# A change to a kernel

A Trainium2 kernel in Tile. Each change is traced through the code before it is run; then its result is given, and at the end why.

## The inputs

From the reference program:

~~~python
kernel_name = 'mk_xattn_ffn_d2_seqx_r4_1a9d7b'
~~~

The reference program's inputs, by name, type and shape:

~~~text
x: float32 [4, 512, 512]
ctx_1024: float32 [4, 512, 256]
L0_xattn_in_proj_w: float32 [512, 256]
L0_xattn_conv_w: float32 [512, 4]
L0_xattn_conv_b: float32 [512]
L0_xattn_x_proj_w: float32 [48, 512]
L0_xattn_dt_proj_w: float32 [512, 16]
L0_xattn_dt_proj_b: float32 [512]
L0_xattn_A_log: float32 [512, 16]
L0_xattn_D: float32 [512]
L0_ffn_gate_weight: float32 [64, 512]
L0_ffn_gate_up_proj: float32 [64, 384, 512]
L0_ffn_down_proj: float32 [64, 512, 192]
L0_ffn_similarity: float32 [64, 64]
L1_xattn_Wq: float32 [512, 2048]
L1_xattn_Wk: float32 [256, 2048]
L1_xattn_Wv: float32 [256, 2048]
L1_xattn_Wo: float32 [2048, 512]
L1_xattn_gq: float32 [128]
L1_xattn_gk: float32 [128]
L1_ffn_w1: float32 [2048, 512]
L1_ffn_w2: float32 [512, 2048]
~~~

## The kernel

This version passes the check below. Parts that the changes do not touch are left out, as marked.

~~~python
from contextlib import ExitStack
import concourse.bass as bass
import concourse.tile as tile
from concourse import mybir
from concourse._compat import with_exitstack
from concourse.masks import make_identity
F32 = mybir.dt.float32
F16 = mybir.dt.float16
BF16 = mybir.dt.bfloat16
I16 = mybir.dt.int16
I32 = mybir.dt.int32
U32 = mybir.dt.uint32
# ... lines 13 to 15 left out
PSUM = bass.MemoryType.PSUM
DRAM = bass.MemoryType.DRAM
P = 128
B, S, DM = 4, 512, 512
NT = B * S // P
NC = DM // P
CTX = 256
EPS = 1e-5
DS, DC, DR = 16, 4, 16
NG = 4
E, TOPK, SEL, FI = 64, 8, 4, 192
# ... lines 27 to 32 left out
ROOM = [next(m for m, end in ROOMS if i < end) for i in range(E)]
BASE = [2 * i + min(i, THREE) for i in range(E + 1)]
ROWS = [sum(ROOM[:i]) for i in range(E + 1)]
NB = BASE[E]
NOV = (B * S * TOPK - (ROOM[-1] - P + 1)) // P
H, HD = 16, 128
HG = 4
KEYS_LATE = [(b, h) for b in (2, 3) for h in range(8, H)]
DH = 2048
RESET = 1e30
MAGIC = 12582912.0
# ... lines 44 to 51 left out
        self.half = pool.tile([P, 1], F32, name="mhalf")
# ... lines 53 to 62 left out
    shape = list(out.shape)
# ... lines 64 to 75 left out
        st = pool.tile([P, 6], F32, name=f"st_{tag}", tag=f"st_{tag}")
# ... lines 77 to 89 left out
    def run(self):
        while self.steps:
            step = min(self.steps, key=lambda x: x[:2])
            self.steps.remove(step)
            self.now, _, f, a = step
            f(*a)
# ... lines 96 to 98 left out
        self.cm, self.x_all, self.dr = cm, x_all, dr
# ... lines 100 to 128 left out
        pt = self.s[t] = self.turned.tile([P, NC, P], F32, name="g_pt", tag="pt")
        for c in range(NC):
            self.nc.tensor.transpose(pt[:, c, :], xn[:, c * P:(c + 1) * P], self.cm.ident)
    def take(self, t):
        if t % 2 == 0:
            self.s["xT"] = self.work.tile([P, NC, 2, P], F32, name="g_xT")
        self.nc.scalar.copy(self.s["xT"][:, :, t % 2, :], self.s.pop(t))
    def logits(self, t):
        nc, xT = self.nc, self.s.pop("xT")
# ... lines 138 to 170 left out
def ssm_phase(ctx, cm, x_all, w, kv, dr):
    tc, nc = cm.tc, cm.nc
    pool = {n: ctx.enter_context(tc.tile_pool(name=f"a_p{n}", bufs=n)) for n in (1, 2, 3, 4, 5, 6)}
    cp = ctx.enter_context(tc.tile_pool(name="a_const", bufs=1))
    small = ctx.enter_context(tc.tile_pool(name="a_small", bufs=2))
    dp = ctx.enter_context(tc.tile_pool(name="a_dram", bufs=1, space=DRAM))
    ps = ctx.enter_context(tc.tile_pool(name="a_ps", bufs=1, space=PSUM))
    py = ctx.enter_context(tc.tile_pool(name="a_py", bufs=1, space=PSUM))
    pda = ctx.enter_context(tc.tile_pool(name="a_pda", bufs=2, space=PSUM))
    KC = CTX // P
    NP = DS // 2
# ... lines 182 to 186 left out
    st = {}
    def load_ctx(b, again=False):
        t = pool[2].tile([P, KC, S + DC - 1], F32, name="ctxb")
        nc.vector.memset(t[:, :, 0:DC - 1], 0.0)
        nc.sync.dma_start(t[:, :, DC - 1:],
                          w["ctxT"][:, b * S:(b + 1) * S].rearrange("(k p) s -> p k s", p=P))
        if again:
            st[b]["ctx"] = t
            return
        st[b] = dict(ctx=t, w=[], u=[], gz=[], delta=[], du=[], bb=[], cb=[],
                     mv=small.tile([P, NC, 2], F32, name="mv"))
# ... lines 198 to 205 left out
    for n, shape in (("conv_w", [P, NC, DC]), ("conv_b", [P, NC]), ("D", [P, NC])):
# ... lines 207 to 212 left out
    for at, rows_ in ((slice(0, DR), slice(0, DR)), (slice(R // 2, R), slice(DR, DR + 2 * DS))):
# ... lines 214 to 221 left out
    half = cp.tile([P, NC], F32, name="half")
# ... lines 223 to 247 left out
            nc.tensor.matmul(pin, winT[:, k, c * P:(c + 1) * P], s["ctx"][:, k, DC - 1:],
                             start=k == 0, stop=k == KC - 1)
# ... lines 250 to 256 left out
        nc.scalar.activation(u, pin, AF.Identity, bias=vecs["conv_b"][:, c:c + 1],
                             scale=vecs["conv_w"][:, c, DC - 1:])
# ... lines 259 to 277 left out
    def turn_fold(c):
        t = wsc.pop(c)
        pt = wsc[c] = pda.tile([P, KC, DC, P], F32, name="pwcv", tag="dA")
# ... lines 281 to 283 left out
    def take_fold(c):
        pt = wsc.pop(c)
# ... lines 286 to 326 left out
    def rows(b, g):
# ... lines 328 to 332 left out
    def dt(b, c):
        pdt = st[b]["pdt"] = ps.tile([P, S], F32, name="pdt", tag="pa")
        nc.tensor.matmul(pdt, dtT[:, c * P:(c + 1) * P], st[b]["xd"][0:DR + 1, :], start=True,
                         stop=True)
    def steps_a(b):
        s = st[b]
        pdt = s.pop("pdt")
        s["e"], s["wt"] = (pool[1].tile([P, S], F32, name=n) for n in ("e", "wt"))
        s["relu"] = pool[5].tile([P, S], F32, name="delta")
        nc.scalar.activation(s["e"], pdt, AF.Abs)
        nc.scalar.activation(s["relu"], pdt, AF.Relu)
        nc.scalar.activation(s["e"], s["e"], AF.Exp, scale=-1.0)
    def steps_ln(b):
        s = st[b]
        nc.scalar.activation(s["wt"], s["e"], AF.Identity, bias=cm.ones[:, 0:1])
# ... lines 348 to 364 stand in the diff
    def load_wv(n):
        g = n // (S // P) % (H // HG)
        cols = slice(g * HG * HD, (g + 1) * HG * HD)
        wvs[n // (S // P)] = t = pool[2].tile([P, KC, HG * HD], F32, name="Wv")
        nc.sync.dma_start(t, w["Wv"][:, cols].rearrange("(k p) e -> p k e", p=P))
    def values(b, n, Wv):
        g, kc = divmod(n, S // P)
        pv = pvs[b, n] = ps.tile([P, HG * HD], F32, name="pv")
        at = slice(DC - 1 + kc * P, DC - 1 + (kc + 1) * P)
        for k in range(KC):
            nc.tensor.matmul(pv, st[b]["ctx"][:, k, at], Wv[:, k, :], start=k == 0,
                             stop=k == KC - 1)
# ... lines 377 to 440 left out
        t = pool[1].tile([P, NC, P], F32, name="yg")
# ... lines 442 to 444 left out
    def ahead(b, s):
# ... lines 446 to 456 left out
            silu_u(b)
        if s == 18:
            project(b)
        if s == 19:
# ... lines 461 to 466 stand in the diff
            silu_gz(b)
        if s == 20 and b + 1 < B:
            load_ctx(b + 1)
        if s == 20 and b + 1 == B:
            load_ctx(0, again=True)
        if s in (26, 28, 30, 31):
            rows(b, (26, 28, 30, 31).index(s))
    def ahead_ends(b, s):
        if s in (16, 28):
# ... lines 476 to 485 stand in the diff
                                                         tag={"sq": "e", "kT": "wt"}[n]),
                key_bank, lambda b: (st[b]["ctx"], DC - 1))
    def key_steps(b, s, ends):
        if b > 0 and ends and s == 0:
            keys.take()
        if b < B - 1:
            for j, at in enumerate((13, 17, 29) if b == 0 else (2, 5, 10, 13, 17, 29)):
                if not ends and s == max(at - 3, 0):
                    keys.load(j, j + 1, pool[2], "k_w")
# ... lines 495 to 544 left out
    rows(0, 0)
    store_fold(2)
    store_fold(3)
    for c in range(NC):
        stats(0, c)
    norm(0)
# ... lines 551 to 557 stand in the diff
    inputs(1)
    load_wcv(1, 0)
    load_wcv(1, 1)
    load_wv(0)
    for g in range(1, DS // NG):
        rows(0, g)
    for q, (b, c, i) in enumerate(seq):
# ... lines 565 to 580 left out
        late = 6 if c == NC - 1 or q < NP else 1
# ... lines 582 to 585 left out
        if i == late:
# ... lines 587 to 589 left out
        if q % 2:
            values((b + 1) % B, q % SL // 2, wvs[q // 8])
        elif q > 0:
            take_values(*last)
# ... lines 594 to 602 stand in the diff
    sums(len(seq) - 1)
    take_values(*last)
    keys.take()
    keys.evict()
    keys.squares()
    keys.take()
    result(B - 1, NC - 1)
def bmid(ap, n):
    return ap.unsqueeze(1).to_broadcast([ap.shape[0], n, ap.shape[1]])
@with_exitstack
def moe_phase(ctx, cm, x_all, w, kv, dr, out):
    tc, nc = cm.tc, cm.nc
    keep = ctx.enter_context(tc.tile_pool(name="b_keep", bufs=1))
    dp = ctx.enter_context(tc.tile_pool(name="b_dram", bufs=1, space=DRAM))
    y_dram = dp.tile([ROWS[E], DM], F32, name="y_dram")
    z_dram = dp.tile([NOV * P, DM], F32, name="z_dram")
    r = dict(wk=keep.tile([P, NT, TOPK], F32, name="wk"),
             pos=keep.tile([P, NT, TOPK], I32, name="pos"),
             tok=keep.tile([P, 3, E], I32, name="tok"),
             widx=keep.tile([P, E], I32, name="widx"),
             nov=keep.tile([E, 1], F32, name="nov"),
# ... lines 624 to 642 stand in the diff
    for t in range(NT):
        for k in range(TOPK):
            combine_slot(cm, gp, x_all, y_dram, wk, pos, t, k)
def combine_slot(cm, pool, x_all, y_dram, wk, pos, t, k):
    nc = cm.nc
    yg = gather(nc, pool, "yg", DM, y_dram[:, :], pos[:, t, k:k + 1])
# ... lines 649 to 655 stand in the diff
    ps = ctx.enter_context(tc.tile_pool(name="r_ps", bufs=1, space=PSUM))
    pt2 = ctx.enter_context(tc.tile_pool(name="r_pt", bufs=2, space=PSUM))
    pl1 = ctx.enter_context(tc.tile_pool(name="r_pl", bufs=1, space=PSUM))
    vec, gp, act, pe = nc.vector, nc.gpsimd, nc.scalar, nc.tensor
    plan = Plan()
    LOW, SL = 11, TOPK
    HALF = NT // 2
# ... lines 663 to 670 stand in the diff
        f = c[name] = cp.tile(list(t.shape), dtype, name=name)
        act.copy(f, t)
    def ones():
        c["ones"] = cp.tile([P, P], F16, name="ones16")
        gp.memset(c["ones"], 1.0)
        c["onesb"] = cp.tile([1, P], BF16, name="onesb")
        gp.memset(c["onesb"], 1.0)
        cast(cm.ident, "ident", F16)
    def likes():
# ... lines 680 to 686 stand in the diff
        gp.affine_select(out=t, in_=cm.ones, pattern=[[1, P]], compare_op=ALU.is_gt, fill=0.0,
                         base=0, channel_multiplier=-1)
        plan.at(plan.now + 5, cast, t, "before", F16)
    def lanes():
        c["lanes"] = cp.tile([E, P], F16, name="lanes")
        act.copy(c["lanes"], c["lane"][0:E, :].to_broadcast([E, P]))
    def rows_16():
        c["col"] = iota([P, 3, E, 2], "col", [[1, 3], [16, E], [0, 2]], dtype=I16)
    def lanes_16():
        c["lin"] = iota([P, P, 2], "lin", [[1, P], [0, 2]], dtype=I16)
    for time, f, *a in ((3, ones), (8, likes), (10, made, "e", [P, E], [[1, E]]),
                        (11, made, "lane", [P, 1], [[0, 1]], 1),
                        (12, made, "tok", [P, NT], [[P, NT]], 1), (14, before),
                        (15, made, "bias", [1, HALF, E], [[0, HALF], [1 << LOW, E]], 0, BF16),
                        (20, lanes), (25, rows_16), (33, lanes_16)):
        plan.at(time, f, *a)
    sim = cp.tile([E, E], F32, name="sim")
# ... lines 704 to 710 stand in the diff
    def count(t):
        if t == 0:
            c["prow"] = small_psum([E, 2 * E])
        pe.matmul(c["prow"], c["ones"][:, 0:E], m48[:, t].rearrange("p a e -> p (a e)"),
                  start=t == 0, stop=t == NT - 1)
        h, i = divmod(t, HALF)
        if i == 0:
            c["mT", h] = ps.tile([E, HALF, P], F16, name=f"pm{h}", tag=f"big{h}")
        pe.transpose(c["mT", h][:, i, :], m48[:, t, 0, :], c["ident"])
# ... lines 720 to 762 left out
    def ranks(h):
        pr = c["rank", h] = ps.tile([P, HALF, E], F32, name=f"pr{h}", tag=f"big{h}")
# ... lines 765 to 777 left out
        at = slice(h * HALF, (h + 1) * HALF)
# ... lines 779 to 785 left out
        at = slice(h * HALF, (h + 1) * HALF)
# ... lines 787 to 802 left out
        act.activation(ot, ol, AF.Copy, scale=c["tok"][:, t:t + 1])
# ... lines 804 to 822 left out
        ks = cp.tile([E, E], F32, name="keys")
# ... lines 824 to 827 left out
        c["at"] = cp.tile([E, E], F16, name="at")
        vec.tensor_scalar(c["at"], c["e"][0:E, :], place, None, ALU.is_equal)
# ... lines 830 to 832 left out
        rows = cp.tile([P, E], F32, name="rows")
# ... lines 834 to 847 left out
    PACE = 2.7
    for t in range(NT):
        at = PACE * t
# ... lines 851 to 855 left out
        at = PACE * (t | 1) + t % 2
# ... lines 857 to 860 left out
    T = PACE * (NT - 1) + 10.6
# ... lines 862 to 878 left out
class Keys:
    KC = CTX // P
    KB = S // P
    def __init__(self, cm, w, kv, small, row, psum, ctx, direct=None):
        self.cm, self.nc, self.w, self.kv = cm, cm.nc, w, kv
        self.small, self.row, self.psum, self.ctx, self.direct = small, row, psum, ctx, direct
        self.wk = {}
        self.pk = self.sq = self.pss = None
    def load(self, h0, h1, pool, tag):
        t = pool.tile([P, self.KC, (h1 - h0) * HD], F32, name="k_w", tag=tag)
        for h in range(h0, h1, HG):
            cols = slice(h * HD, min(h + HG, h1) * HD)
            self.nc.sync.dma_start(t[:, :, cols.start - h0 * HD:cols.stop - h0 * HD],
                                   self.w["Wk"][:, cols].rearrange("(k p) e -> p k e", p=P))
        for h in range(h0, h1):
            self.wk[h] = t[:, :, (h - h0) * HD:(h - h0 + 1) * HD]
    def task(self, b, h):
        ctx, at = self.ctx(b)
        pk = self.psum([HD, S], "pk")
        for k in range(self.KC):
            self.nc.tensor.matmul(pk, self.wk[h][:, k, :], ctx[:, k, at:at + S], start=k == 0,
                                  stop=k == self.KC - 1)
        self.pk = b, h, pk
    def evict(self):
        if self.pk is None:
            return
        b, h, pk = self.pk
        sq, kT = self.row("sq"), self.row("kT")
        self.nc.scalar.activation(sq, pk, AF.Square)
        self.nc.scalar.activation(kT, pk, AF.Copy, scale=self.cm.gkq)
        self.nc.sync.dma_start(self.kv["k"][b, h], kT)
        self.pk, self.sq = None, (b * H + h, sq)
    def squares(self):
        if self.sq is None:
            return
        i, sq = self.sq
        pss = self.psum([P, self.KB], "kpss")
        for j in range(self.KB):
            self.nc.tensor.matmul(pss[:, j:j + 1], sq[:, j * P:(j + 1) * P], self.cm.ones[:, 0:1],
                                  start=True, stop=True)
        self.sq, self.pss = None, (i, pss)
    def take(self):
        if self.pss is None:
            return
        i, pss = self.pss
        if self.direct is None:
            ms = self.small.tile([P, self.KB], F32, name="k_ms")
        else:
            ms, self.direct = self.direct[:, 0:self.KB], self.direct[:, self.KB:]
        self.nc.scalar.activation(ms, pss, AF.Copy, bias=EPS, scale=1.0 / HD)
        if self.direct is None:
            self.nc.sync.dma_start(self.kv["ms"][:, i * self.KB:(i + 1) * self.KB], ms)
        self.pss = None
def gather(nc, pool, name, width, table, index):
    n = index.shape[0]
    t = pool.tile([P, width], F32, name=name)
    nc.gpsimd.indirect_dma_start(out=t[0:n, :], out_offset=None, in_=table,
                                 in_offset=bass.IndirectOffsetOnAxis(ap=index, axis=0))
    return t
class Expert:
    def __init__(self, cm, wp, sp, yp, ps, pg, po, w, xn_dram):
        self.cm, self.nc = cm, cm.nc
        self.wp, self.sp, self.yp, self.ps, self.pg, self.po = wp, sp, yp, ps, pg, po
        self.w, self.xn_dram = w, xn_dram
    def load(self, widx, toks):
        s = {}
        self.load_rows(s, toks)
        self.load_weights(s, widx)
        return s
# ... lines 948 to 957 left out
    def turn_x(self, s, j):
# ... lines 959 to 961 left out
        if j == 0:
            s["xT"] = self.sp.tile([P, NC, 3 * P], F32, name="xT")
        n = s["n"][j]
        pt = self.ps.tile([P, NC, P], F32, name="pt")
# ... lines 966 to 990 left out
    def down(self, s, outs):
        nc, n, h, wd, W = self.nc, s["n"], s["h"], s["wd"], DM // 2
        rows = [slice(j * P, j * P + m) for j, m in enumerate(n)]
        halves = slice(0, FL), slice(FL, P)
        narrow = len(n) == 3 and n[2] <= P // 2
        wide = n[:2] if narrow else n
        pos = [self.po.tile([P, DM], F32, name="po") for _ in n]
# ... lines 998 to 1006 left out
        for j, m in enumerate(wide):
            half = halves[j % 2]
# ... lines 1009 to 1021 left out
class Experts:
    def __init__(self, cm, w, dr, y_dram, r, wp):
        self.cm, self.w, self.dr, self.y_dram, self.r, self.wp = cm, w, dr, y_dram, r, wp
        self.st = [{} for _ in range(E)]
        self.ex = Expert(cm, wp, None, None, None, None, None, w, dr["xn"])
    def load_weights(self, i):
        if i < E:
            self.ex.load_weights(self.st[i], self.r["widx"][:, i:i + 1])
    def load_rows(self, i):
        if i < E:
# ... lines 1032 to 1041 stand in the diff
        ex.yp = ctx.enter_context(tc.tile_pool(name="e_y", bufs=3))
        ex.ps = ctx.enter_context(tc.tile_pool(name="e_ps", bufs=2, space=PSUM))
        ex.pg = ctx.enter_context(tc.tile_pool(name="e_pg", bufs=3, space=PSUM))
# ... lines 1045 to 1055 stand in the diff
            self.load_rows(i + 2)
            self.load_weights(i + 2)
            keys.take()
            for m in range(3):
                if 1 <= i <= E:
                    ex.gate_up(st[i - 1], m)
                if i < E:
                    ex.turn_x(st[i], m)
            if i >= 2 and key_list:
                key_list.pop(0)()
# ... lines 1066 to 1097 stand in the diff
    c = {}
    codes, chosen = r["codes"], r["chosen"]
    wt = r["weights"] = pool.tile([P, NT, E], F32, name="wt")
    tmp = pool.tile([P, NT, E], F32, name="slot_tmp")
    LOW = 11
    top = pool.tile([P, NT, TOPK], F32, name="slot_top")
    def rooms():
        place, room, nov = r["place"], r["room"], r["nov"]
        t = pool.tile([E, 1], F32, name="s_t")
        for n, (less, end) in enumerate(LESS):
# ... lines 1108 to 1115 left out
        first = c["first"] = pool.tile([E, 1], F32, name="s_first")
        for n, (less, end) in enumerate(LESS):
# ... lines 1118 to 1122 left out
        gp.iota(i, pattern=[[0, 1]], base=0, channel_multiplier=1 << LOW)
# ... lines 1124 to 1128 left out
    def many():
        pp = ps.tile([1, 1], F32, name="pmany", tag="pt")
        pe.matmul(pp, r["nov"], cm.ones[0:E, 0:1], start=True, stop=True)
        vec.tensor_copy(r["many"], pp)
# ... lines 1133 to 1139 left out
    def load():
        nc.sync.dma_start(wt, dr["z"][:, :, 0, 0:E].rearrange("t p e -> p t e"))
# ... lines 1142 to 1150 left out
    def remap(q):
        at = slice(q * NC, (q + 1) * NC)
        pt = ps.tile([E, NC, P], F32, name="pwT", tag="pt")
# ... lines 1154 to 1161 left out
    def inside(n):
# ... lines 1163 to 1167 left out
            vec.tensor_tensor(codes, codes, bmid(c["first"], NT), ALU.add)
# ... lines 1169 to 1180 left out
            vec.tensor_reduce(r["wk"][:, :, k:k + 1], tmp, AX.X, ALU.add)
# ... lines 1182 to 1184 left out
        vec.tensor_tensor(r["wk"], r["wk"], f, ALU.mult)
        vec.tensor_scalar(f, top, -1.0, 0.0, ALU.add, ALU.max)
        vec.tensor_copy(r["pos"], f)
    KB = S // P
    late = {b * H + h for b, h in KEYS_LATE}
# ... lines 1190 to 1196 left out
    def key_norms(step):
# ... lines 1198 to 1205 left out
        else:
            a0, a1 = (step - 2) * P, min((step - 1) * P, n)
            pt = ps.tile([P, P], F32, name="kpt", tag="pt")
            pe.transpose(pt[0:a1 - a0, :], c["rk"][:, a0:a1], cm.ident)
            rows = pool.tile([P, P], F32, name="krows")
# ... lines 1211 to 1218 left out
    calls = [(load,), (rooms,), (many,), (row, "limit"), (row, "first"), (weigh, 0), (weigh, 1)]
# ... lines 1220 to 1225 left out
def rest(ctx, cm, x_all, w, xn_dram, z_dram, r, many):
    tc, nc = cm.tc, cm.nc
    vec, gp = nc.vector, nc.gpsimd
    cp = ctx.enter_context(tc.tile_pool(name="o_const", bufs=1))
    p2 = ctx.enter_context(tc.tile_pool(name="o_p2", bufs=2))
    shape = [P, NT, TOPK]
    def iota(shape, name, pattern, mult=0, dtype=F32):
        t = cp.tile(shape, I32, name=f"o_{name}_i")
        gp.iota(t, pattern=pattern, base=0, channel_multiplier=mult)
        f = cp.tile(shape, dtype, name=f"o_{name}")
        vec.tensor_copy(f, t)
        return f
# ... lines 1238 to 1245 left out
    with tc.tile_pool(name="o_ps", bufs=1, space=PSUM) as ps:
# ... lines 1247 to 1297 left out
        pos = cp.tile(shape, I32, name="o_pos")
# ... lines 1299 to 1319 left out
        done = cp.tile([E, NOV], F32, name="o_done")
# ... lines 1321 to 1323 left out
        rows = cp.tile([P, NOV], F32, name="o_rows")
# ... lines 1325 to 1331 left out
    wp = ctx.enter_context(tc.tile_pool(name="o_w", bufs=1))
    ps = ctx.enter_context(tc.tile_pool(name="o_eps", bufs=1, space=PSUM))
    pg = ctx.enter_context(tc.tile_pool(name="o_pg", bufs=3, space=PSUM))
    ex = Expert(cm, wp, wp, wp, ps, pg, ps, w, xn_dram)
    with tc.For_i(0, many, 1) as i:
        at = wp.tile([P, 2], I32, name="o_at")
        vec.tensor_copy(at[:, 0:1], tok[:, bass.ds(i, 1)])
        vec.tensor_copy(at[:, 1:2], widx[:, bass.ds(i, 1)])
        s = ex.load(at[:, 1:2], [at[:, 0:1]])
        ex.turn_x(s, 0)
        for m in range(3):
            ex.gate_up(s, m)
        ex.down(s, [z_dram[bass.ds(i * P, P), :]])
    combine(cm, x_all, z_dram, wo, pos)
class Ternary:
    def __init__(self, cm, keep, w):
        self.cm, self.w = cm, w
# ... lines 1349 to 1368 stand in the diff
                ready.append(load(*loads.pop(0)))
        def add(n, c):
            fetch()
            nc.vector.tensor_reduce(self.part[n][:, c:c + 1], ready.pop(0), AX.X, ALU.add,
                                    apply_absolute_value=True)
        def mean(n):
            one = pool.tile([P, 1], F32, name="wone")
            nc.vector.tensor_reduce(one, self.part[n], AX.X, ALU.add)
            pm = ps.tile([P, 1], F32, name="pm", tag="pt")
            nc.tensor.matmul(pm, cm.ones, one, start=True, stop=True)
            nc.vector.tensor_scalar(self.mean[n], pm, 1.0 / (DM * DH), EPS, ALU.mult, ALU.max)
            nc.vector.reciprocal(self.ws[n], self.mean[n])
        def round_(n, c):
            fetch()
# ... lines 1383 to 1400 stand in the diff
    pmm = ctx.enter_context(tc.tile_pool(name="c_pmm", bufs=3, space=PSUM))
    psc = ctx.enter_context(tc.tile_pool(name="c_psc", bufs=2, space=PSUM))
    ptr = ctx.enter_context(tc.tile_pool(name="c_ptr", bufs=2, space=PSUM))
    pav = ctx.enter_context(tc.tile_pool(name="c_pav", bufs=1, space=PSUM))
    W4 = HG * HD
    KB = S // P
    NG4 = H // HG
    half = pool[1].tile([P, HG], F32, name="half")
    nc.vector.memset(half, -0.5)
    groups = [(b, g) for b in range(B) for g in range(NG4)]
    heads = [(b, g, h) for b, g in groups for h in range(HG)]
    xnTs, st = {}, {}
# ... lines 1413 to 1422 stand in the diff
            nc.vector.scalar_tensor_tensor(x_all[:, t, :], yg, wk[:, t, k:k + 1], x_all[:, t, :],
                                           ALU.mult, ALU.add)
    def stats(t, name):
        sts = small.tile([P, 6], F32, name=f"st_{name}")
        nc.vector.bn_stats(sts, x_all[:, t, :])
        mv = small.tile([P, 2], F32, name=f"mv_{name}")
        nc.vector.bn_aggr(mv, sts)
        ve = small.tile([P, 1], F32, name=f"ve_{name}")
        nc.gpsimd.tensor_scalar(ve, mv[:, 1:2], EPS, None, ALU.add)
        rstd = small.tile([P, 1], F32, name=f"rstd_{name}")
        nc.gpsimd.tensor_tensor(rstd, ve, half[:, 0:1], ALU.pow)
        st[name, t] = mv, rstd
# ... lines 1435 to 1439 left out
    def turn_x(t):
        xn = st.pop(("c", t))
        pt = ptr.tile([P, NC, P], F32, name="pt")
# ... lines 1443 to 1446 left out
    def load_q(j):
        if j < len(groups):
            b, g = groups[j]
            s = st[b, g] = {}
            s["Wq"] = pool[2].tile([P, NC, W4], F32, name="Wq")
            nc.sync.dma_start(s["Wq"], w["Wq"][:, g * W4:(g + 1) * W4].rearrange(
                "(c p) e -> p c e", p=P))
# ... lines 1454 to 1458 left out
    def load_kv(n):
        if n < len(heads):
            b, g, h = heads[n]
            kT = pool[3].tile([HD, S], F32, name="kT")
            nc.sync.dma_start(kT, kv["k"][b, g * HG + h])
            rk = pool[2].tile([HD, S], F32, name="rk")
            first = (b * H + g * HG + h) * KB
            r = kv["r"][first:first + KB, :].rearrange("n p -> (n p)")
            nc.sync.dma_start(rk, r.unsqueeze(0).to_broadcast([HD, S]))
            vs[n] = pool[4].tile([P, KB, HD], F32, name="v")
            nc.sync.dma_start(vs[n], kv["v"][b, g, :, :, h * HD:(h + 1) * HD])
            ks[n] = kT, rk
    def norm_k(n):
        if n < len(heads):
            kT, rk = ks[n]
# ... lines 1474 to 1496 left out
    def turn_q(b, g, i):
        s = st[b, g]
        if i == 0:
            s["qT"] = pool[2].tile([HD, HG, S], F32, name="qT")
        qn = s.pop("q")
        pt = ptr.tile([P, HG, P], F32, name="pqt", tag="pt")
# ... lines 1503 to 1507 left out
        pscore = psc.tile([P, S], F32, name="psc")
        nc.tensor.matmul(pscore, st[b, g]["qT"][:, h, i * P:(i + 1) * P], ks[n],
                         start=True, stop=True)
# ... lines 1511 to 1514 left out
        nc.scalar.activation(e, pscore, AF.Exp, bias=mx, accum_out=tot)
        es[n, i] = e, tot
# ... lines 1517 to 1520 left out
    def turn(n, i):
        if i == 0:
            eTs[n] = pool[1].tile([P, KB, S], F32, name="eT")
        e, _ = es.pop((n, i))
        pt = ptr.tile([P, KB, P], F32, name="pet", tag="pt")
# ... lines 1526 to 1528 left out
    def values(n):
        po = pav.tile([HD, S], F32, name="po")
        eT, v = eTs.pop(n), vs.pop(n)
        for kc in range(KB):
            nc.tensor.matmul(po, v[:, kc, :], eT[:, kc, :], start=kc == 0, stop=kc == KB - 1)
        oTs[n] = pool[7].tile([HD, S], F32, name="oT")
# ... lines 1535 to 1545 left out
    NH = DH // P
    CH = 512
    w1 = tern.out[0].rearrange("p (c o) -> p c o", c=NC)
    w2 = tern.out[1].rearrange("p (k o) -> p k o", k=NH)
    ff = {}
    def scales(mx, wm, name):
# ... lines 1552 to 1555 left out
        de = small.tile([P, 1], F32, name=f"de{name}")
        nc.vector.tensor_scalar(de, mx, 1.0 / 127.0, wm, ALU.mult, ALU.mult)
        return sc, de
    def turn_b(qT, q, n, name):
        pt = ptr.tile([P, n, P], BF16, name=f"pt{name}", tag="pt")
# ... lines 1561 to 1563 left out
    def ffn_x(t):
        xn = normed(t, "d")
        mx = small.tile([P, 1], F32, name="mxa")
        nc.vector.tensor_reduce(mx, xn, AX.X, ALU.max, apply_absolute_value=True)
        ff[t] = scales(mx, tern.mean[0], "a")
    def ffn_xq(t):
        sc, de = ff.pop(t)
        xq = pool[1].tile([P, DM], BF16, name="xq")
        quantize(nc, xq, st.pop(("d", t)), sc)
        ff[t] = de, xq
    def ffn_xT(t):
        de, xq = ff.pop(t)
# ... lines 1576 to 1592 stand in the diff
                                apply_absolute_value=True)
    def ffn_h(t):
        hid, hmx = ff.pop(t)
# ... lines 1596 to 1602 stand in the diff
        at = slice(n * CH, (n + 1) * CH)
        quantize(nc, hq[:, at], hid[:, at], sc)
# ... lines 1605 to 1621 stand in the diff
        nc.sync.dma_start(out[t * P:(t + 1) * P, :], ff.pop(t))
    front, back = {}, {}
    def put(where, u, f, *a):
        where.setdefault(u, []).append((f, *a))
    last = len(groups) - 1
    for n, (b, g, h) in enumerate(heads):
        j = n // HG
        u = n * KB
# ... lines 1630 to 1643 left out
        at = n % H
        if b + 1 < B:
# ... lines 1646 to 1648 left out
            if 0 <= 3 * (at - 1) < NC * TOPK:
                put(back, u + 2, fetch, min(3, NC * TOPK - 3 * (at - 1)))
            if at >= 11 and at < 15:
                t = (b + 1) * NC + at - 11
                put(back, u + 1, stats, t, "c")
                put(back, u + 3, normed, t, "c")
                put(front, u + 4, turn_x, t)
        if b > 0 and h == 1:
            t = (b - 1) * NC + g
            put(back, u + 2, stats, t, "d")
# ... lines 1659 to 1702 stand in the diff
        later(end, stats, i, "c")
        later(end + 2.5, normed, i, "c")
        later(end + 3, turn_x, i)
        for g, t in ((0, end + 4), (1, end + 9)):
            later(t, queries, 0, g, i)
            later(t + 5.5, norm_q, 0, g)
            later(t + 8, scale_q, 0, g)
            later(t + 8.5, turn_q, 0, g, i)
        later(end + 14, scores, 0, i)
        if i < KB - 1:
# ... lines 1713 to 1745 stand in the diff
            scores(n, i)
        if i == 2:
            values(n - 1)
        turn(*divmod(u - 2, KB))
        do(front, u)
        if n < len(heads):
            weights(*divmod(u - 1, KB))
        do(back, u)
# ... lines 1754 to 1762 stand in the diff
        take_projected(last, i)
        stats(t0 + i, "d")
    for i in range(2):
        project(last, i, psc, "psc")
    for i in range(2):
        first(i)
    ffn_x(t0)
    ffn_xq(t0)
    ffn_xT(t0)
# ... lines 1772 to 1785 stand in the diff
            ffn_xT(t + 1)
        if i < NC:
            for k in range(4):
                ffn_max(t, k)
            ffn_h(t)
            for k in range(4):
                ffn_hq(t, k)
        if i > 0:
            ffn_y(t - 1)
# ... lines 1795 to 1798 left out
def whole(ctx, tc, io):
    nc = tc.nc
    keep = ctx.enter_context(tc.tile_pool(name="keep", bufs=1))
    x_all = keep.tile([P, NT, DM], F32, name="x_all")
    cm = Common(tc, keep)
    dp = ctx.enter_context(tc.tile_pool(name="kv", bufs=1, space=DRAM))
    kv = dict(v=dp.tile([B, H // HG, P, S // P, HG * HD], F32, name="v_dram"),
# ... lines 1806 to 1808 left out
    dr = dict(xn=dp.tile([B * S, DM], F32, name="xn_dram"),
# ... lines 1810 to 1860 left out
~~~

## The check

Each version is built for the chip and then run in the instruction-level simulator with its race detector on. The run must end, and the outputs must be finite and agree with the reference within bounds. A version can fail by a data race, a semaphore race, a deadlock, NaN or inf, wrong values, a read of memory that it has not written, or a refusal by the build. The simulator fills memory that was never written with NaN and refuses most reads of bytes that still belong to an earlier tile. Tile gives a tile its slot at its first write; tiles of one tag take their slots in the order in which the code first writes them, while other ready work may be reordered; a deadlock over slots is found when the kernel is built.

## Change 1, to the kernel above

~~~diff
--- before.py
+++ after.py
@@ -348,17 +348,21 @@
         s["ln"] = (pool[5].tile([P, S], F32, name="ln", tag="gz") if b == 0 else
                    ps.tile([P, S], F32, name="ln", tag="pin"))
         nc.scalar.activation(s["ln"], s["wt"], AF.Ln)
-    def steps_b(b, c):
+    def steps_b(b):
         s = st[b]
         e, wt, ln = s["e"], s["wt"], s["ln"]
         nc.vector.scalar_tensor_tensor(e, wt, 1.0, e, ALU.subtract, ALU.subtract)
         nc.vector.tensor_tensor(e, ln, e, ALU.subtract)
         delta = s.pop("relu")
         nc.vector.tensor_tensor(delta, delta, e, ALU.add)
+        s["delta"].append(delta)
+    def step_du(b):
+        s = st[b]
+        c = len(s["du"])
+        delta = s["delta"][c]
         du = pool[5].tile([P, S], F32, name="du")
         nc.gpsimd.tensor_tensor(du, delta, s["u"][c], ALU.mult)
         nc.gpsimd.memset(delta[:, 0:1], RESET)
-        s["delta"].append(delta)
         s["du"].append(du)
     VT = H // HG * (S // P)
     pvs, wvs = {}, {}
@@ -461,6 +465,10 @@
             take_project(b)
         if s in (20, 22, 24, 26):
             steps_a(b)
+        if s in (21, 23, 25):
+            dt(b, (s - 19) // 2)
+        if s in (22, 24, 26, 28):
+            step_du(b)
         if s in (21, 23, 25, 27):
             steps_ln(b)
         if s == 29:
@@ -476,10 +484,10 @@
             decays((b - 1) * SL + s + 2, early=True)
         if s in (29, 31) and b + 1 < B:
             load_wcv(b + 1, (s - 29) // 2)
-        if s in (19, 21, 23, 25):
-            dt(b, (s - 19) // 2)
+        if s == 19:
+            dt(b, 0)
         if s in (21, 23, 25, 27):
-            steps_b(b, (s - 21) // 2)
+            steps_b(b)
     def key_bank(shape, name):
         return ps.tile(shape, F32, name=name, tag=keys.banks[name == "kpss"])
     keys = Keys(cm, w, kv, small, lambda n: pool[1].tile([P, S], F32, name=f"k_{n}",
@@ -551,7 +559,8 @@
     dt(0, 0)
     steps_a(0)
     steps_ln(0)
-    steps_b(0, 0)
+    steps_b(0)
+    step_du(0)
     decays(0)
     decays(1)
     inputs(0)
@@ -594,9 +603,10 @@
         last = (b + 1) % B, q % SL // 2
         sums(q - 1)
         if q in (1, 3, 10):
-            dt(0, len(st[0]["du"]) + (q == 3))
+            dt(0, len(st[0]["delta"]) + (q == 3))
         if q in (3, 5, 12):
-            steps_b(0, len(st[0]["du"]))
+            steps_b(0)
+            step_du(0)
         if b + 1 < B:
             ahead_ends(b + 1, q % SL)
         key_steps(b, q % SL, True)
@@ -624,19 +634,20 @@
              room=keep.tile([E, 1], F32, name="room"),
              many=keep.tile([1, 1], I32, name="many"))
     tern = Ternary(cm, keep, w)
+    late = ctx.enter_context(tc.tile_pool(name="b_late", bufs=1))
     with ExitStack() as es:
         more = es.enter_context(tc.tile_pool(name="b_more", bufs=1))
         keys = Keys(cm, w, kv, es.enter_context(tc.tile_pool(name="b_small", bufs=2)), None, None,
                     None)
         with tc.manual_schedule(), tc.tile_pool(name="e_w", bufs=4) as wp:
             ex = Experts(cm, w, dr, y_dram, r, wp)
-            route(cm, x_all, w, kv, dr, r, more, keys, ex)
-            ex.run(tern, more, keys, kv)
-        many = nc.values_load(r["many"][0:1, 0:1], min_val=0, max_val=NOV)
+            route(cm, x_all, w, kv, dr, r, more, late, keys, ex)
+            many = nc.values_load(r["many"][0:1, 0:1], min_val=0, max_val=NOV)
+            ctx_k = ex.run(tern, more, late, keys, kv)
         with tc.If(many > 0):
             rest(cm, x_all, w, dr["xn"], z_dram, r, many)
     with tc.manual_schedule():
-        attend(cm, x_all, w, kv, y_dram, r["wk"], r["pos"], tern, out)
+        attend(cm, x_all, w, kv, y_dram, r["wk"], r["pos"], tern, late, ctx_k, keys.wk, out)
 @with_exitstack
 def combine(ctx, cm, x_all, y_dram, wk, pos):
     gp = ctx.enter_context(cm.tc.tile_pool(name="b_comb", bufs=8))
@@ -649,7 +660,7 @@
     nc.vector.scalar_tensor_tensor(x_all[:, t, :], yg, wk[:, t, k:k + 1], x_all[:, t, :],
                                    ALU.mult, ALU.add)
 @with_exitstack
-def route(ctx, cm, x_all, w, kv, dr, r, more, keys, ex):
+def route(ctx, cm, x_all, w, kv, dr, r, more, late, keys, ex):
     tc, nc = cm.tc, cm.nc
     cp = ctx.enter_context(tc.tile_pool(name="r_const", bufs=1))
     p2 = ctx.enter_context(tc.tile_pool(name="r_p2", bufs=2))
@@ -663,8 +674,8 @@
     c = {}
     def small_psum(shape, dtype=F32):
         return ps.tile(shape, dtype, name="psmall")
-    def iota(shape, name, pattern, mult=0, dtype=I32):
-        t = cp.tile(shape, dtype, name=name)
+    def iota(shape, name, pattern, mult=0, dtype=I32, long=False):
+        t = late.tile(shape, dtype, name=name, tag="hq") if long else cp.tile(shape, dtype, name=name)
         gp.iota(t, pattern=pattern, base=0, channel_multiplier=mult)
         return t
     def cast(t, name, dtype=F32):
@@ -680,7 +691,7 @@
         gp.affine_select(out=sim, in_=sim, pattern=[[1, E]], compare_op=ALU.not_equal, fill=1.0,
                          base=0, channel_multiplier=-1)
     def made(name, shape, pattern, mult=0, dtype=F32):
-        t = iota(shape, f"{name}_i", pattern, mult)
+        t = iota(shape, f"{name}_i", pattern, mult, long=name == "bias")
         plan.at(plan.now + 5, cast, t, name, dtype)
     def before():
         t = cp.tile([P, P], F32, name="before_i")
@@ -704,7 +715,7 @@
     nc.sync.dma_start(sim, w["similarity"])
     router = Gate(cm, x_all, w, dr, cp, p2, pt2, pl1)
     m48 = r["m48"] = more.tile([P, NT, 2, E], F16, name="m48")
-    mT = cp.tile([E, NT, P], F16, name="mT")
+    mT = late.tile([E, NT, P], F16, name="mT", tag="Th")
     def mask(t):
         z = router.top(t)
         vec.tensor_scalar(m48[:, t], z[:, 1:, 0:E], 0.0, None, ALU.is_lt)
@@ -1032,10 +1043,10 @@
             self.ex.load_rows(self.st[i], [
                 self.r["tok"][0:min(P, ROOM[i] - j * P), j, i:i + 1]
                 for j in range(BASE[i + 1] - BASE[i])])
-    def run(self, tern, more, keys, kv):
+    def run(self, tern, more, late, keys, kv):
         with ExitStack() as es:
-            self.run_in(es, tern, more, keys, kv)
-    def run_in(self, ctx, tern, more, keys, kv):
+            return self.run_in(es, tern, more, late, keys, kv)
+    def run_in(self, ctx, tern, more, late, keys, kv):
         cm, ex, st = self.cm, self.ex, self.st
         tc = cm.tc
         ex.sp = ctx.enter_context(tc.tile_pool(name="e_s", bufs=2))
@@ -1045,11 +1056,12 @@
         ex.po = ctx.enter_context(tc.tile_pool(name="e_po", bufs=3, space=PSUM))
         tp = ctx.enter_context(tc.tile_pool(name="e_t", bufs=2))
         kp = ctx.enter_context(tc.tile_pool(name="e_k", bufs=1))
-        key_list = key_tasks(keys, self.w, kp, ex.ps)
+        key_list, ctx_k = key_tasks(keys, self.w, kp, late, ex.ps)
         slots, norms = slot_tasks(cm, self.dr, kv, self.r, more, ex.ps)
         tasks = slots + tern.tasks(tp, ex.ps) + norms
         many = len(tasks)
         done = 0
+        QUOTA = 46
         self.load_rows(0)
         self.load_rows(1)
         for i in range(E + 2):
@@ -1066,32 +1078,38 @@
             if i >= 2:
                 ends = list(range(ROWS[i - 2], ROWS[i - 1], P)) + [ROWS[i - 1]]
                 ex.down(st[i - 2], [self.y_dram[r0:r1, :] for r0, r1 in zip(ends, ends[1:])])
-                while tasks and done < (i - 1) * many / E:
+                while tasks and done < (i - 1) * many / QUOTA:
                     tasks.pop(0)()
                     done += 1
             keys.squares()
         assert not tasks and not key_list
-def key_tasks(keys, w, pool, ps):
+        return ctx_k
+def key_tasks(keys, w, pool, late, ps):
     nc = keys.nc
-    left = [(1, h) for h in range(3, H)] + [(b, h) for b in (2, 3) for h in (6, 7)]
+    left = [(b, h) for b in (2, 3) for h in (6, 7)] + [(1, h) for h in range(3, H)]
+    late_b = KEYS_LATE[0][0]
     ctx = {}
     keys.row = lambda n: pool.tile([P, S], F32, name=f"k_{n}")
     keys.psum = lambda shape, name: ps.tile(shape, F32, name=name, tag="pt")
     keys.ctx = lambda b: (ctx[b], 0)
     def load(b0, h0, b, h):
         if b != b0:
-            t = ctx[b] = pool.tile([P, CTX // P, S], F32, name="k_ctx")
+            t = ctx[b] = late.tile([P, CTX // P, S], F32, name="k_ctx",
+                                   tag="hq" if b > late_b else "Th")
             nc.sync.dma_start(t, w["ctxT"][:, b * S:(b + 1) * S].rearrange("(k p) s -> p k s",
                                                                            p=P))
-        if h // HG != h0 // HG:
-            keys.load(h // HG * HG, (h // HG + 1) * HG, pool, "k_w")
+        if h // (2 * HG) != h0 // (2 * HG):
+            h0 = h // (2 * HG) * 2 * HG
+            keys.load(h0, h0 + 2 * HG, late, "hid")
     def task(n):
         keys.task(*left[n])
         keys.evict()
         if n + 1 < len(left):
             load(*left[n], *left[n + 1])
+        else:
+            load(*left[n], late_b, KEYS_LATE[0][1])
     load(-1, -1, *left[0])
-    return [lambda n=n: task(n) for n in range(len(left))]
+    return [lambda n=n: task(n) for n in range(len(left))], ctx
 def slot_tasks(cm, dr, kv, r, pool, ps):
     nc = cm.nc
     vec, gp, act, pe = nc.vector, nc.gpsimd, nc.scalar, nc.tensor
@@ -1349,20 +1367,23 @@
         self.out = [keep.tile([P, NC * DH], BF16, name=f"w{n}") for n in (1, 2)]
         self.mean = [keep.tile([P, 1], F32, name=f"wmean{n}") for n in (1, 2)]
         self.identb = keep.tile([P, P], BF16, name="identb")
-        self.part = [keep.tile([P, NC], F32, name=f"part{n}") for n in (1, 2)]
+        self.part = [keep.tile([P, 2 * NC], F32, name=f"part{n}") for n in (1, 2)]
         self.ws = [keep.tile([P, 1], F32, name=f"ws{n}") for n in (1, 2)]
     def tasks(self, pool, ps):
         cm, nc = self.cm, self.cm.nc
+        L = NC * DH // (2 * NC)
         def load(n, c):
-            t = pool.tile([P, DH], F32, name="wf")
-            src = self.w[f"w{n + 1}T"].rearrange("(c p) o -> c p o", p=P)
+            t = pool.tile([P, L], F32, name="wf")
             if n == 0:
-                nc.sync.dma_start(t, src[c])
+                nc.sync.dma_start(t, self.w["w1T"][c // 2 * P:(c // 2 + 1) * P,
+                                                   c % 2 * L:(c % 2 + 1) * L])
             else:
-                nc.sync.dma_start(t.rearrange("p (k o) -> p k o", k=NC),
-                                  src[c * NC:(c + 1) * NC].rearrange("k p o -> p k o"))
+                k = L // DM
+                src = self.w["w2T"].rearrange("(k p) o -> p k o", p=P)
+                nc.sync.dma_start(t.rearrange("p (k o) -> p k o", k=k),
+                                  src[:, c * k:(c + 1) * k, :])
             return t
-        loads = [(n, c) for n in range(2) for _ in range(2) for c in range(NC)]
+        loads = [(n, c) for n in range(2) for _ in range(2) for c in range(2 * NC)]
         ready = []
         def fetch():
             if loads:
@@ -1383,18 +1404,18 @@
             t = ready.pop(0)
             nc.vector.tensor_scalar(t, t, self.ws[n], 1.0, ALU.mult, ALU.min)
             nc.vector.tensor_scalar(t, t, -1.0, MAGIC, ALU.max, ALU.add)
-            nc.scalar.activation(self.out[n][:, c * DH:(c + 1) * DH], t, AF.Copy, bias=-MAGIC)
+            nc.scalar.activation(self.out[n][:, c * L:(c + 1) * L], t, AF.Copy, bias=-MAGIC)
         nc.vector.tensor_copy(self.identb, cm.ident)
         calls = [(fetch,)]
         for n in range(2):
-            calls += [(add, n, c) for c in range(NC)] + [(mean, n)]
-            calls += [(round_, n, c) for c in range(NC)]
+            calls += [(add, n, c) for c in range(2 * NC)] + [(mean, n)]
+            calls += [(round_, n, c) for c in range(2 * NC)]
         return [lambda f=f, a=a: f(*a) for f, *a in calls]
 def quantize(nc, out, t, scale):
     nc.vector.tensor_scalar(t, t, scale, MAGIC, ALU.mult, ALU.add)
     nc.gpsimd.tensor_scalar(out, t, -MAGIC, 1.0, ALU.add, ALU.mult)
 @with_exitstack
-def attend(ctx, cm, x_all, w, kv, y_dram, wk, pos, tern, out):
+def attend(ctx, cm, x_all, w, kv, y_dram, wk, pos, tern, late, ctx_k, wk_k, out):
     tc, nc = cm.tc, cm.nc
     pool = {n: ctx.enter_context(tc.tile_pool(name=f"c_p{n}", bufs=n)) for n in (1, 2, 3, 4, 7)}
     small = ctx.enter_context(tc.tile_pool(name="c_small", bufs=3))
@@ -1413,10 +1434,14 @@
     ks, vs, eTs, oTs, es = {}, {}, {}, {}, {}
     rows = [(t, k) for t in range(NT) for k in range(TOPK)]
     ygs = []
-    def fetch(n):
+    def fetch(n, into=None):
         for _ in range(n):
             t, k = rows.pop(0)
-            ygs.append((gather(nc, pool[4], "yg", DM, y_dram[:, :], pos[:, t, k:k + 1]), t, k))
+            yg = pool[4].tile([P, DM], F32, name="yg") if into is None else into
+            nc.gpsimd.indirect_dma_start(
+                out=yg, out_offset=None, in_=y_dram[:, :],
+                in_offset=bass.IndirectOffsetOnAxis(ap=pos[:, t, k:k + 1], axis=0))
+            ygs.append((yg, t, k))
     def add(n):
         for _ in range(n):
             yg, t, k = ygs.pop(0)
@@ -1576,17 +1601,22 @@
         xT = pool[1].tile([P, NC, P], BF16, name="Tx")
         turn_b(xT, xq, NC, "x")
         ff[t] = de, xT
-    def ffn_up(t):
-        de, xT = ff.pop(t)
-        turn = t >= NT - NC and t % 2
-        hid = pool[1].tile([P, DH], F32, name="hid", tag="eT" if turn else "hid")
-        for n in range(DH // CH):
+    def ffn_up(t, half):
+        if half == 0:
+            de, xT = ff.pop(t)
+            turn = t >= NT - NC and t % 2
+            hid = (pool[1] if turn else late).tile([P, DH], F32, name="hid",
+                                                   tag="eT" if turn else "hid")
+            ff[t] = hid, small.tile([P, DH // CH], F32, name="hmx")
+            ff["up", t] = de, xT
+        de, xT = ff["up", t]
+        hid = ff[t][0]
+        for n in range(2 * half, 2 * half + 2):
             ph = pmm.tile([P, CH], F32, name="ph", tag="pmm")
             for c in range(NC):
                 nc.tensor.matmul(ph, xT[:, c, :], w1[:, c, n * CH:(n + 1) * CH],
                                  start=c == 0, stop=c == NC - 1)
             nc.scalar.activation(hid[:, n * CH:(n + 1) * CH], ph, AF.Gelu, scale=de)
-        ff[t] = hid, small.tile([P, DH // CH], F32, name="hmx")
     def ffn_max(t, n):
         hid, hmx = ff[t]
         nc.vector.tensor_reduce(hmx[:, n:n + 1], hid[:, n * CH:(n + 1) * CH], AX.X, ALU.max,
@@ -1596,7 +1626,7 @@
         mx = small.tile([P, 1], F32, name="mxb")
         nc.vector.tensor_reduce(mx, hmx, AX.X, ALU.max)
         turn = t >= NT - NC and t % 2
-        hq = pool[2 if turn else 1].tile([P, DH], BF16, name="hq", tag="qT" if turn else "hq")
+        hq = (pool[2] if turn else late).tile([P, DH], BF16, name="hq", tag="qT" if turn else "hq")
         ff[t] = hid, hq, *scales(mx, tern.mean[1], "b")
     def ffn_hq(t, n):
         hid, hq, sc, de = ff[t]
@@ -1605,17 +1635,17 @@
     def ffn_hT(t, n):
         hid, hq, sc, de = ff[t]
         if n == 0:
-            ff["hT"] = pool[1].tile([P, NH, P], BF16, name="Th")
+            ff["hT"] = late.tile([P, NH, P], BF16, name="Th")
         turn_b(ff["hT"][:, n * 8:(n + 1) * 8, :], hq[:, n * 8 * P:(n + 1) * 8 * P], 8, "h")
-    def ffn_down(t):
+    def ffn_down(t, half):
+        if half == 0:
+            ff["po", t] = pmm.tile([P, DM], F32, name="pf", tag="pmm")
+        po, hT = ff["po", t], ff["hT"]
+        for c in range(half * NH // 2, (half + 1) * NH // 2):
+            nc.tensor.matmul(po, hT[:, c, :], w2[:, c, :], start=c == 0, stop=c == NH - 1)
+    def ffn_y(t):
         *_, de = ff.pop(t)
-        hT = ff.pop("hT")
-        po = pmm.tile([P, DM], F32, name="pf", tag="pmm")
-        for c in range(NH):
-            nc.tensor.matmul(po, hT[:, c, :], w2[:, c, :], start=c == 0, stop=c == NH - 1)
-        ff[t] = de, po
-    def ffn_y(t):
-        de, po = ff.pop(t)
+        po = ff.pop(("po", t))
         y = ff[t] = pool[1].tile([P, DM], F32, name="y", tag="sq" if t >= NT - NC else "xn_d")
         nc.vector.scalar_tensor_tensor(y, po, de, x_all[:, t, :], ALU.mult, ALU.add)
     def store(t):
@@ -1659,44 +1689,48 @@
             put(back, u + 4, ffn_x, t)
             put(back, u + 5, ffn_xq, t)
             put(front, u + 6, ffn_xT, t)
-            put(front, u + 7, ffn_up, t)
+            put(front, u + 7, ffn_up, t, 0)
+            put(front, u + 11, ffn_up, t, 1)
+            for k, at in enumerate((8, 9, 12, 12)):
+                put(back, u + at, ffn_max, t, k)
+            put(back, u + 12, ffn_h, t)
             for k in range(4):
-                put(back, u + 8 + k // 2, ffn_max, t, k)
-                put(back, u + 10 + k // 2, ffn_hq, t, k)
-            put(back, u + 9, ffn_h, t)
-            put(front, u + 12, ffn_hT, t, 0)
-            put(front, u + 13, ffn_hT, t, 1)
-            put(front, u + 15, ffn_down, t)
-            put(back, u + 16, ffn_y, t)
-            put(back, u + 17, store, t)
+                put(back, u + 13 + k // 2, ffn_hq, t, k)
+            put(front, u + 14, ffn_hT, t, 0)
+            put(front, u + 15, ffn_hT, t, 1)
+            put(front, u + 15, ffn_down, t, 0)
+            put(front, u + 19, ffn_down, t, 1)
+            put(back, u + 20, ffn_y, t)
+            put(back, u + 21, store, t)
     def do(where, u):
         for f, *a in where.pop(u, []):
             f(*a)
     n_ms = len(KEYS_LATE) * KB
     ms = pool[1].tile([P, n_ms], F32, name="k_ms")
-    ctx_k = {}
-    def load_ctx(b, tag):
-        t = ctx_k[b] = pool[1].tile([P, CTX // P, S], F32, name="k_ctx", tag=tag)
-        nc.sync.dma_start(t, w["ctxT"][:, b * S:(b + 1) * S].rearrange("(k p) s -> p k s", p=P))
-    keys = Keys(cm, w, kv, small, lambda n: pool[7].tile([P, S], F32, name=f"k_{n}", tag="oT"),
-                lambda shape, name: (pav if name == "kpss" else psc).tile(
-                    shape, F32, name=name, tag="po" if name == "kpss" else "psc"),
+    inside = [False]
+    def key_row(n):
+        if not inside[0]:
+            return pool[7].tile([P, S], F32, name=f"k_{n}", tag="oT")
+        return (late.tile([P, S], F32, name="k_kT", tag="Th") if n == "kT" else
+                pool[1].tile([P, S], F32, name="k_sq", tag="xn_d"))
+    def key_bank(shape, name):
+        if name == "kpss":
+            return pav.tile(shape, F32, name=name, tag="po")
+        return (pmm.tile(shape, F32, name=name, tag="pmm") if inside[0] else
+                psc.tile(shape, F32, name=name, tag="psc"))
+    keys = Keys(cm, w, kv, small, key_row, key_bank,
                 lambda b: (ctx_k[b], 0), direct=ms)
-    first, end = KEYS_LATE[0][1], KEYS_LATE[-1][1] + 1
-    load_ctx(2, "hq")
-    keys.load(first, end, pool[1], "hid")
+    keys.wk = wk_k
+    first = KEYS_LATE[0][1]
     load_q(0)
-    load_ctx(3, "Th")
     load_kv(0)
-    load_q(1)
-    load_kv(1)
-    load_kv(2)
     steps = []
     def later(time, f, *a):
         steps.append((time, len(steps), f, a))
     GAP, FLIGHT = 1.25, 3.5
+    wide = pool[1].tile([P, KB, S], F32, name="yg_first", tag="eT")
     for n in range(NC * TOPK):
-        later(n * GAP, fetch, 1)
+        later(n * GAP, fetch, 1, wide[:, n - KB] if KB <= n < 2 * KB else None)
         later(n * GAP + FLIGHT, add, 1)
     for i in range(NC):
         end = (i + 1) * TOPK * GAP + FLIGHT
@@ -1713,33 +1747,41 @@
             later(end + 18, weights, 0, i)
         if i < KB - 2:
             later(end + 19, turn, 0, i)
-    for n in range(3):
-        later(4 + 2 * n, norm_k, n)
+    for f, n, time in ((load_q, 1, 6), (load_kv, 1, 12), (load_kv, 2, 18),
+                       (norm_k, 0, 20.5), (norm_k, 1, 30.5), (norm_k, 2, 40.5)):
+        later(time, f, n)
     def some_keys(b, h):
+        keys.task(b, h)
         keys.squares()
-        keys.task(b, h)
+        keys.evict()
         keys.take()
-        keys.evict()
     def last_keys():
-        keys.squares()
-        keys.take()
         rsqrt(nc, small, ms, ms, "late")
-        pr = pav.tile([n_ms, P], F32, name="pkr", tag="po")
+        pr = ptr.tile([n_ms, P], F32, name="pkr", tag="pt")
         nc.tensor.transpose(pr, ms, cm.ident)
-        rows = pool[7].tile([n_ms, P], F32, name="k_rows", tag="oT")
+        rows = pool[1].tile([n_ms, P], F32, name="k_rows", tag="xn_d")
         nc.scalar.copy(rows, pr)
         for b in (2, 3):
             at = (b * H + first) * KB
             nc.sync.dma_start(kv["r"][at:at + n_ms // 2, :],
                               rows[(b - 2) * n_ms // 2:(b - 1) * n_ms // 2, :])
-    for i, (b, h) in enumerate(KEYS_LATE):
-        later(5 + 2.7 * i, some_keys, b, h)
-    later(5 + 2.7 * len(KEYS_LATE), last_keys)
+    for i in range(H // 2):
+        later(2.6 * i if i < 7 else 22, some_keys, *KEYS_LATE[i])
+    later(26, keys.squares)
+    later(26.5, keys.take)
     for *_, f, a in sorted(steps, key=lambda x: x[:2]):
         f(*a)
     load_q(2)
     load_o(0, 0)
     load_kv(3)
+    inside[0] = True
+    for i in range(H // 2):
+        u = KB * (i + 1) + 3
+        put(front, u, keys.task, *KEYS_LATE[H // 2 + i])
+        put(back, u, keys.evict)
+        put(front, u + 1, keys.squares)
+        put(back, u + 1, keys.take)
+    put(back, KB * (H // 2 + 1) + 4, last_keys)
     for u in range(KB, len(heads) * KB + 2):
         n, i = divmod(u, KB)
         if n < len(heads):
@@ -1754,9 +1796,9 @@
         if u == len(heads) * KB:
             weights(*divmod(u - 1, KB))
     values(len(heads) - 1)
-    do(front, u + 2)
-    do(back, u + 3)
-    do(back, u + 4)
+    for u in range(u + 1, u + 10):
+        do(front, u)
+        do(back, u)
     assert not front
     t0 = (B - 1) * NC
     def first(i):
@@ -1772,14 +1814,16 @@
     for i in range(NC + 1):
         t = t0 + i
         if i < NC:
-            ffn_up(t)
+            ffn_up(t, 0)
+            ffn_up(t, 1)
         if i > 0:
             ffn_hT(t - 1, 0)
             ffn_hT(t - 1, 1)
         if i + 2 < NC:
             project(last, i + 2, psc, "psc")
         if i > 0:
-            ffn_down(t - 1)
+            ffn_down(t - 1, 0)
+            ffn_down(t - 1, 1)
         if i + 1 < NC:
             ffn_x(t + 1)
             ffn_xq(t + 1)
~~~

### Trace

1. The diff in order.
   - `steps_b` is split. `step_du` makes the `du` tile (tag `du`) and sets the RESET column, and `dt` calls 1 to 3 move from `ahead_ends` to `ahead`.
   - The prologue and the `q in (3, 5, 12)` calls follow the split.
   - `moe_phase` gains pool `late` (bufs=1). `values_load` of `r["many"]` moves inside the manual schedule, above `ex.run`. `ctx_k` is returned.
   - `route`: `bias_i` goes to `late` tag `hq`, `mT` to tag `Th`.
   - `run`/`key_tasks`: QUOTA 46, new order of `left`, contexts in `Th`/`hq`, eight heads of Wk in `hid`.
   - `Ternary`: chunks of L = 1024, `part` widened to 8.
   - `attend`: `fetch` takes `into`; `ffn_up` and `ffn_down` are halved; later times; late keys split between the start and the main loop; longer drain.

2. `steps_b`/`step_du`. For b ≥ 1, `steps_b` runs in `ahead_ends` at s = 21, 23, 25, 27 and appends to `s["delta"]`. `step_du` runs at s = 22, 24, 26, 28 and takes `c = len(s["du"])` = 0, 1, 2, 3. Can `delta[c]` be missing? The append is one step earlier each time, so it is present. For b = 0, `dt(0, len(delta) + (q == 3))` runs at q = 1, 3, 10 with len 1, 1, 3. At q = 3 the steps_b call follows, so the channels are 1, 2, 3. Closed.

3. `late` tags. `Th`: `mT` takes 16·128·2 = 4096 bytes, `k_ctx` 2·512·4 = 4096, `Th` 16·128·2 = 4096. `hq`: `bias_i` takes 8·64·4 = 2048, `k_ctx` 4096, `hq` 2048·2 = 4096. `hid`: Wk for 8 heads takes 2·1024·4 = 8192, which matches `hid` at 8192. No slot is outgrown.

4. `key_tasks` order. `left` has 17 entries: (2,6), (2,7), (3,6), (3,7), then (1,3) to (1,15).
   - The first load puts context 2 in `Th` and heads 0-7 in `hid`, because -1 // 8 = -1 differs from 0.
   - (2,7) to (3,6) puts context 3 in `hq`. (3,7) to (1,3) puts context 1 in `Th`, after the last task with context 2.
   - (1,7) to (1,8) loads heads 8-15.
   - The last task calls `load(1, 15, 2, 8)`, which puts context 2 back in `Th` and leaves the weights alone.
   
   Does `attend` find both contexts and heads 8-15? Yes: `ctx_k[2]`, `ctx_k[3]` and `wk_k[8..15]` are all live, and pool `late` outlives the inner stack.

5. The moved read. The new text is `many = nc.values_load(r["many"][0:1, 0:1], min_val=0, max_val=NOV)` followed by `ctx_k = ex.run(tern, more, late, keys, kv)`. Who writes `r["many"]` before that? The tile is only created in `moe_phase` by `keep.tile([1, 1], I32, name="many")`. The printed writer is `vec.tensor_copy(r["many"], pp)` in `many()` of `slot_tasks`.
   - `slot_tasks` is called from `run_in`, and `(many,)` is the third entry of `calls`.
   - Those calls run only through `tasks.pop(0)()` in the expert loop, first at i = 2. All of that is inside `ex.run`, after the read.
   - Its inputs are late too. `rooms()`, the second entry, fetches `r["nov"]` with the place and room data, and `many()` multiplies `r["nov"]` by ones.
   
   Could a dependency pull the writer ahead of the load? Dependencies follow the order of the code, so a read traced first gets no edge from a later write. It could at most become a write-after-read edge. In the old order the read stood after `ex.run` and saw the value.

6. Could `route` fill the tile under the same name? Several route lines are left out. The printed `route` uses the placement data, and the printed producer of this tile is the one above, with its operand `r["nov"]` and its matmul in `ex.ps` under tag `pt`. On the printed lines the word at `r["many"]` has never been written when the load reads it.

7. `Ternary`. L = 4·2048/8 = 1024. For n = 0, c = 0 to 7 reads row block c // 2 and half c % 2, and writes `out[:, c*1024:(c+1)*1024]`, so the order matches the old block of 2048. For n = 1, k = 2 and the blocks are 2c and 2c+1. Middle trip c = 3: blocks 6, 7 at columns 3072 to 4095. Last trip c = 7: blocks 14, 15. There are 32 loads against 2·(8 + 8) uses. Closed.

8. QUOTA 46. Could the key norms run before the keys? The ternary calls now number 1 + 2·(8 + 1 + 8) = 35 and `norms` stands last in `tasks`. The 17 key tasks run at i = 2 to 18. Only slots ahead of the norms could bring them forward, and 35 ternary calls alone sit in front. The exact total rests on left-out lines, but norms come near the end of 46 trips.

9. `fetch` into `wide`. n = 4 to 7 use `wide[:, 0]` to `wide[:, 3]`, each [128, 512]. The adds are at n·1.25 + 3.5, at most 12.25, and the first `turn(0, 0)`, which needs tag `eT`, is at 13.5 + 19 = 32.5. Closed.

10. `rk` has two slots, and `load_kv(2)` at 18 comes before `norm_k(0)` at 20.5. Does this lock? The DMA waits on a reader on another queue, and that reader reads only `rk` 0 and `kT` 0, loaded earlier. The key store at 22 waits behind it without feeding `norm_k(0)`. No cycle.

11. Late keys. The first eight (b = 2) read `Th`, and their squares and take end at 26 and 26.5. The b = 3 tasks run at u = 7, 11, ..., 35 and read `hq`, while their kT rows reuse `Th`, by then free of context 2. `last_keys` at back 40 follows the last take at 36. `direct` has 64 columns = 16·4. The first FFN user is at u = 68 + 7 = 75.

12. FFN halves. Max is at 8, 9, 12, 12, `ffn_h` at 12, quantize at 13 and 14, turns at 14 and 15, down at 15 and 19, y at 20, store at 21. Next group's `ffn_x` falls on 20 and wants tag `xn_d`, which y still holds until the store at 21. That store is on the sync queue and needs only y, already written, so the printed lines show no cycle. The last group has u = 244 and its store at 265, and the drain covers 258 to 266.

13. Weighing. The one certain fault is step 5: on every schedule the register load of `r["many"]` comes before the only printed writer. It is met at the end of routing, before attention is reached. The fill pattern is also no valid trip count, but the read itself is refused first. The `xn_d` overlap of step 12 is only a possible trouble. The forecast is a read of memory that was never written.

Verdict before the run: it reads memory that it has not written, or goes out of bounds (chance of passing: 4 in 100).

### Result

The version read memory that it had not written, or went out of bounds.

~~~text
RuntimeError: Attempt to read data for sbuf tensor many_4236 (id: 726) accessed memory that's potentially conflicting with
  - k_sq_4194 (line 493, id: 716)
~~~

## Trying a fix

Step 5 found this fault: many_4236 (id 726) is r["many"], read by values_load before ex.run reaches its writer, many() in slot_tasks. Its bytes still carry k_sq_4194 (id 716), an earlier row of tag-shared key squares. The read has to follow ex.run, as it did before the change.

~~~diff
--- before.py
+++ after.py
@@ -643,6 +643,6 @@
             ex = Experts(cm, w, dr, y_dram, r, wp)
             route(cm, x_all, w, kv, dr, r, more, late, keys, ex)
-            many = nc.values_load(r["many"][0:1, 0:1], min_val=0, max_val=NOV)
             ctx_k = ex.run(tern, more, late, keys, kv)
+        many = nc.values_load(r["many"][0:1, 0:1], min_val=0, max_val=NOV)
         with tc.If(many > 0):
             rest(cm, x_all, w, dr["xn"], z_dram, r, many)
~~~

The load again follows the traced tensor_copy into r["many"], so it waits for that write, and it stands outside the manual schedule where the passing kernel had it. ctx_k keeps its value for attend. No space is added. What remains is a second fault that this one hid: the late tiles, the halved ffn_up and ffn_down with their PSUM slots, or the tag xn_d, where y of one group and the next normed tile meet. Chance of passing: 72 in 100.

The patched version passed the check.

The pass confirms that the misplaced load was the whole failure in the simulator; no second fault showed. It does not test the chip, where the patched version was not run. The patch cures the fault: the load now follows the write of the count. It gives up the load's place inside the manual schedule. A load kept there but below `ex.run` would also follow the write; no run tested that place.

## Why change 1 failed

The rule that decides, that most reads of bytes that still belong to an earlier tile are refused, comes from the stated check and the message; that a read traced before the write of its tile gets no edge from that write is from step 5. Before the change the load stood below `ex.run`, outside the manual schedule, so the `tensor_copy` in `many()` came first and the register held the computed count.

A chip would be harmed too: by the code, the trip count of `tc.For_i(0, many, 1)` and the `tc.If(many > 0)` would come from leftover bytes, with no write to wait for. The result on a chip is not run.

The trace in hindsight. Step 5 decided it, and it holds. Step 8 counts the ternary calls as "1 + 2·(8 + 1 + 8) = 35", which recounts correctly. Its sentence that only slots ahead of the norms could bring them forward is false: the loop runs tasks up to `(i - 1) * many / QUOTA`, and `many` counts all tasks, so more slots ahead push the norms to later trips. Its conclusion does not need that sentence.

Step 12 is right that the next group's `ffn_x` falls on 20: groups start 16 units apart and `ffn_x` is put at `u + 4`, so 16 + 4 = 20.

Step 13 is wrong in one detail: it takes the bytes behind `many` to hold the fill pattern, but the message gives them to an earlier tile. The missing write, on which the forecast rests, stands. The pass of the patched version settles, for the simulator, the doubts over `xn_d` (12), key norms (8) and `rk` (10). Steps 6 and 8 rested partly on left-out lines.

To carry over. When a change moves a read of a tile, such as a register load, or the write that it needs, find the instruction that writes the bytes read and check that it is traced before the read, inside calls too.
